# A change to a kernel

A Trainium2 kernel in Tile. Each change is traced through the code before it is run; then its result is given, and at the end why.

## The inputs

From the reference program:

~~~python
kernel_name = 'mk_xattn_ffn_d1_seqx_r4_2eec75'
~~~

The reference program's inputs, by name, type and shape:

~~~text
x: float32 [32, 128, 512]
ctx_2048: float32 [32, 128, 512]
L0_xattn_Wq: float32 [128, 128]
L0_xattn_bq: float32 [128]
L0_xattn_Wk: float32 [128, 128]
L0_xattn_bk: float32 [128]
L0_xattn_Wv: float32 [128, 128]
L0_xattn_bv: float32 [128]
L0_xattn_Wo: float32 [128, 128]
L0_xattn_bo: float32 [128]
L0_ffn_w_gate: float32 [2048, 512]
L0_ffn_w_up: float32 [2048, 512]
L0_ffn_w_down: float32 [512, 2048]
~~~

## The kernel

This version passes the check below. Parts that the changes do not touch are left out, as marked.

~~~python
import heapq
from contextlib import ExitStack
import numpy as np
import concourse.bass as bass
import concourse.tile as tile
from concourse import mybir
from concourse._compat import with_exitstack
F32 = mybir.dt.float32
FR = mybir.dt.float32r
BF = mybir.dt.bfloat16
F8 = mybir.dt.float8e4
AF = mybir.ActivationFunctionType
ALU = mybir.AluOpType
AX = mybir.AxisListType
PSUM = bass.MemoryType.PSUM
DRAM = bass.MemoryType.DRAM
MAGIC = 12582912.0
EPS = 1e-5
CFG = {
    "a": 17509.3,
    "a2": 9932.1,
    "a3": 18519.2,
# ... lines 23 to 56 left out
RINGS = {
    "xt": 2, "ct": 2, "cv": 2, "ln": 1, "R": 1, "RR": 1, "X": 1, "va": 3, "xd": 3, "qk": 4,
    "pS": 1, "pT": 1, "P": 5, "pa": 1, "U": 2, "N": 1, "xr": 1, "RB": 1, "x1": 4, "l2": 1,
    "xq": 1, "xqT": 2, "pf": 3, "z0": 2, "z1": 1, "hl": 2, "y": 1, "yq": 2, "ot": 1,
}
class Plan:
    LAT = {"pe": 0.2, "act": 0.2, "dve": 0.15, "pool": 0.15, "sp": 0.0}
    TABLE = 1.28
    DMA = (0.45, 0.65, 1.3)
    TURN = 0.1
    COLD = 0.1
    MODE = {"full": 0, "fast": 0, "half": 1, "cols": 2}
    def __init__(self, nc, rings, cfg):
        self.nc = nc
        self.free = dict.fromkeys(("pe", "act", "dve", "pool", "sp", "dma"), 0.0)
        self.port = {"dve": 0.0, "pool": 0.0}
# ... lines 73 to 76 left out
        self.now = 0.0
        self.done = 0.0
        self.eng = None
        self.table = None
        self.mode = 0
        self.locked = False
        self.tail = 0
    def put(self, ring, n=1):
        for _ in range(n):
            heapq.heappush(self.slots[ring], self.now)
    def mark(self, *key):
        self.marks[key] = self.now
    def add(self, name, gen):
        self.tasks.append([self.cfg[name], 0.0, None, gen, name, 0.0, None, 0.0])
    def step(self, t):
        self.now = max(t[1], t[7] + self.LAT[t[6]]) if t[6] else t[1]
# ... lines 93 to 123 left out
    def start(self, t, e):
# ... lines 125 to 129 left out
        if e == "pe":
            turn = self.MODE[k or "full"] != self.mode
            if turn:
                s = max(s, self.free[e] + self.TURN)
            if k in ("half", "fast") and (turn or s > self.free[e] + 0.1):
                s += self.COLD
        elif e == "pool":
            s = max(s, self.port["dve"])
        elif k == "port":
# ... lines 139 to 195 left out
):
    nc = tc.nc
    NB, C, T = x.shape
    NI = wgt.shape[1] // 128
    const = ctx.enter_context(tc.tile_pool(name="const", bufs=1))
    wts = ctx.enter_context(tc.tile_pool(name="wts", bufs=1))
    xp = ctx.enter_context(tc.tile_pool(name="xp", bufs=2))
    rp = ctx.enter_context(tc.tile_pool(name="rp", bufs=1))
    sp = ctx.enter_context(tc.tile_pool(name="sp", bufs=1))
    pp = ctx.enter_context(tc.tile_pool(name="pp", bufs=RINGS["P"]))
    op = ctx.enter_context(tc.tile_pool(name="op", bufs=1))
    sm = ctx.enter_context(tc.tile_pool(name="sm", bufs=2))
    fp = ctx.enter_context(tc.tile_pool(name="fp", bufs=1))
    ch = ctx.enter_context(tc.tile_pool(name="ch", bufs=2))
    x1p = ctx.enter_context(tc.tile_pool(name="x1p", bufs=RINGS["x1"]))
    dr = ctx.enter_context(tc.tile_pool(name="dr", bufs=3, space=DRAM))
    ps_s = ctx.enter_context(tc.tile_pool(name="ps_s", bufs=1, space=PSUM))
    ps_t = ctx.enter_context(tc.tile_pool(name="ps_t", bufs=1, space=PSUM))
    ps_a = ctx.enter_context(tc.tile_pool(name="ps_a", bufs=1, space=PSUM))
    ps_f = ctx.enter_context(tc.tile_pool(name="ps_f", bufs=3, space=PSUM))
    MHALF = const.tile([128, 1], F32, name="MHALF")
    nc.vector.memset(MHALF, -0.5)
    ones = const.tile([128, 128], F32, name="ones")
    nc.vector.memset(ones, 1.0)
    MAG = const.tile([128, 1], F32, name="MAG")
    nc.vector.memset(MAG, MAGIC)
    NMAG = const.tile([128, 1], F32, name="NMAG")
    nc.vector.memset(NMAG, -MAGIC)
    zeros = const.tile([128, 1], F32, name="zeros")
    nc.vector.memset(zeros, 0.0)
    vas = []
    for i in range(3):
        va = const.tile([128, 4, 8, 32], F32, name=f"va{i}")
        nc.gpsimd.memset(va[:, :, :, 16:32], 1.0)
        vas.append(va)
    qss = [sp.tile([128, 2, T], FR, name=f"qs{i}") for i in range(4)]
    kss = [sp.tile([128, 2, T], FR, name=f"ks{i}") for i in range(4)]
    CW = const.tile([128, 387], F32, name="CW")
    WQ, WK, WVT, BRP, MASK = CW[:, 0:128], CW[:, 128:256], CW[:, 256:384], CW[:, 384:386], CW[:, 386:387]
    CM = const.tile([128, 386], F32, name="CM")
    EYE, WOT, HADF, BVO = CM[:, 0:128], CM[:, 128:256], CM[:, 256:384], CM[:, 384:386]
    ROPE = const.tile([128, 2, T], F32, name="ROPE")
    COS, SIN = ROPE[:, 0, :], ROPE[:, 1, :]
    HAD = const.tile([128, 128], FR, name="HAD")
    BO = const.tile([128, 1], F32, name="BO")
    E = {"pe": nc.tensor, "act": nc.scalar, "dve": nc.vector, "pool": nc.gpsimd}
    WGQ = wts.tile([128, 4, NI * 128], F8, name="WGQ")
    WUQ = wts.tile([128, 4, NI * 128], F8, name="WUQ")
    WDQ = wts.tile([128, NI, 512], F8, name="WDQ")
    SW = const.tile([128, 3], F32, name="SW")
    p = Plan(nc, RINGS, CFG)
    p.tail = NB - 2
    st = [dict() for _ in range(NB)]
    NU = 2 * NB
    def s_const():
# ... lines 251 to 260 left out
        pb = ps_f.tile([128, 512], F32, name="pf")
# ... lines 262 to 266 left out
    def s_init():
        yield "on", "cw"
        z = zeros[:, :, None].to_broadcast([128, 2, T])
        for i in range(4):
            yield ("dve", "pool"), (1.13, 1.4), "port"
            E[p.eng].tensor_scalar(kss[i], z, MASK, None, ALU.add)
            p.mark("ks", i)
    SC = const.tile([128, 3], F32, name="SC")
    acc = const.tile([128, 12], F32, name="acc")
# ... lines 276 to 280 left out
    WT = {}
    WR = ("z0", "z1", "z0", "y")
    def s_w():
        for n in range(24):
            m, k = divmod(n % 12, 4)
            src = srcs[m][0][k]
            yield "get", WR[n % 4]
            yield "dma", 2.9
            w = fp.tile([128, 2048], F32, name=WR[n % 4], bufs=2 if WR[n % 4] == "z0" else 1)
            nc.sync.dma_start(out=w.rearrange("p (j i) -> p j i", j=4) if m == 2 else w, in_=src)
            WT[n] = w
            p.marks["w", n] = p.done
            p.now = p.done - 2.9
    def s_w1():
# ... lines 295 to 305 left out
        pw = ps_f.tile([128, 512], F32, name="pf")
# ... lines 307 to 315 left out
    def s_w2():
        yield "on", "sw"
        for n in range(12, 24):
            m, k = divmod(n % 12, 4)
            yield "on", "w", n
            yield ("pool", "dve"), (2.7, 1.25)
            w = WT[n]
            E[p.eng].tensor_scalar(w, w, SC[:, m : m + 1], MAGIC, ALU.mult, ALU.add)
            p.mark("w2", n)
    def s_w3():
        for n in range(12, 24):
            yield "on", "w2", n
            yield "dve", 1.2
            w = WT[n]
            nc.vector.tensor_scalar(w, w, MAGIC - 1.0, MAGIC + 1.0, ALU.max, ALU.min)
            p.mark("w3", n)
    def s_w4():
        for n in range(12, 24):
            m, k = divmod(n % 12, 4)
            yield "on", "w3", n
            yield "act", 1.95
            nc.scalar.activation(srcs[m][1][:, k, :], WT.pop(n), AF.Identity, bias=NMAG, saturate=False)
            p.put(WR[n % 4])
            if k == 3:
                p.mark("wr", m)
    def ln_stats(src, g):
        yield "dve", 0.6
        bs = sm.tile([128, 6], F32, name=g + "bs")
        nc.vector.bn_stats(bs, src)
        yield "dve", 0.08
        mv = sm.tile([128, 2], F32, name=g + "mv")
        nc.vector.bn_aggr(mv, bs)
        yield "dve", 0.14
        r = sm.tile([128, 1], F32, name=g + "rstd")
        nc.vector.tensor_scalar(r, mv[:, 1:2], EPS, None, ALU.add)
        yield "pool", 0.52
        r2 = sm.tile([128, 1], F32, name=g + "rstd2")
        nc.gpsimd.tensor_tensor(r2, r, MHALF, ALU.pow)
        yield "dve", 0.2
        nm = sm.tile([128, 1], F32, name=g + "nm")
        nc.vector.tensor_scalar(nm, mv[:, 0:1], r2, -1.0, ALU.mult, ALU.mult)
        return nm, r2
    def s_load():
        for b in range(NB):
# ... lines 360 to 365 left out
            s["x"] = xp.tile([128, T], F32, name="xt")
            nc.sync.dma_start(out=s["x"], in_=x[b])
            yield "dma", 0.73
            s["c"] = xp.tile([128, T], F32, name="ct")
            nc.sync.dma_start(out=s["c"], in_=cx[b])
            p.marks["ld", b] = p.done
    def proj(ps, r, ct, ln):
        for dh in range(2):
            w = bass.ds(64 * r + 32 * dh, 32)
            nc.tensor.matmul(ps[64 * dh + 32 : 64 * dh + 64, :], WK[:, w], ct, start=True, stop=True)
            nc.tensor.matmul(ps[64 * dh : 64 * dh + 32, :], WQ[:, w], ln, start=True, stop=True)
    def s_a():
        for b in range(NB):
# ... lines 379 to 382 left out
            nm, r = yield from ln_stats(xt, "a")
            yield "get", "ln"
            yield "act", 0.59
            ln = xp.tile([128, T], F32, name="ln", bufs=1)
# ... lines 387 to 390 left out
    def s_a2():
        for b in range(NB):
# ... lines 393 to 398 left out
            yield "get", "pf"
            yield "pe", 0.98, "cols"
            pr = ps_f.tile([128, 512], F32, name="pf")
            proj(pr, 0, ct, ln)
            yield "get", "R"
            yield "act", 0.585
            R = rp.tile([128, T], F32, name="R")
            nc.scalar.activation(R, pr, AF.Identity, bias=BRP[:, 0:1])
# ... lines 407 to 409 left out
            RR = rp.tile([128, T], F32, name="RR")
            nc.sync.dma_start(out=RR[0:64, :], in_=R[64:128, :])
            yield "dma", 0.4, 0.56
            nc.sync.dma_start(out=RR[64:128, :], in_=R[0:64, :])
            p.marks["rr", b] = p.done
            yield "get", "pf"
            yield "pe", 0.98, "cols"
            pq = ps_f.tile([128, 512], F32, name="pf")
            proj(pq, 1, ct, ln)
            p.put("ln")
            p.put("ct")
            yield "get", "X"
            yield "act", 0.585
            X = rp.tile([128, 4, T], FR, name="X")
            nc.scalar.activation(X[:, 1, :], pq, AF.Identity, bias=BRP[:, 1:2])
# ... lines 425 to 432 left out
            xd = s["xd"] = dr.tile([8, 128, T], FR, name="xd")
# ... lines 434 to 439 left out
    def s_v():
        for b in range(NB):
# ... lines 442 to 446 left out
            yield "get", "pf"
            yield "pe", 0.94
            pv = ps_f.tile([128, 512], F32, name="pf")
            for kt in range(4):
                nc.tensor.matmul(
                    pv[:, bass.ts(kt, 128)], ct[:, bass.ts(kt, 128)], WVT, start=True, stop=True
                )
            p.put("cv")
            yield "get", "va"
            yield "act", 0.48
            nc.scalar.copy(
                vas[b % 3].rearrange("p k h d -> p (k h) d")[:, :, 0:16],
# ... lines 459 to 462 left out
    def s_a3():
        for b in range(NB):
# ... lines 465 to 467 left out
            R, RR, X = s["R"]
# ... lines 469 to 515 left out
    SQ = {}
    def s_mpe():
        for u in range(NU):
# ... lines 519 to 521 left out
            for n in range(8):
# ... lines 523 to 526 left out
                ps = ps_s.tile([128, 2, 512], F32, name="pS")
# ... lines 528 to 532 left out
    def s_mdve():
        for u in range(NU):
            M = sm.tile([128, 16], F32, name="M")
# ... lines 536 to 545 left out
    def s_mfin():
        for u in range(NU):
# ... lines 548 to 552 left out
            M = SQ.pop(u)
# ... lines 554 to 556 left out
            pm = ps_f.tile([128, 512], F32, name="pf")
            nc.tensor.transpose(pm[0:16, 0:128], M, EYE)
            yield "act", 0.2
            mT = sm.tile([16, 2, 128], FR, name="mT")
# ... lines 561 to 565 left out
            md = dr.tile([2, 4, 512], FR, name="md")
# ... lines 567 to 574 left out
    TQ = {}
    def s_epe():
        for u in range(NU):
# ... lines 578 to 580 left out
            for n in range(8):
# ... lines 582 to 585 left out
                ps = ps_t.tile([128, 2, 512], F32, name="pT")
# ... lines 587 to 592 left out
    def s_eact():
        for u in range(NU):
            for n in range(8):
                yield "at", 0.5 * u + n / 16
                yield "get", "P"
                yield "on", "t", u, n
                yield "act", 0.86, "exp"
                P = pp.tile([128, 2, T], F32, name="P")
                nc.scalar.activation(P, TQ[u, n], AF.Exp, scale=0.25)
                TQ[u, n] = P
                p.put("pT")
                p.mark("p", u, n)
    def s_eav():
        for u in range(NU):
            b, hf = divmod(u, 2)
            va = vas[b % 3]
            yield "on", "va", b
            yield "get", "pa"
            for kt in range(4):
                yield "at", 0.5 * u + kt / 8
                yield "on", "p", u, 2 * kt + 1
                yield "pe", 0.98, "cols"
                if kt == 0:
                    av = ps_a.tile([128, 512], F32, name="pav")
                for t in range(2):
                    P = TQ.pop((u, 2 * kt + t))
                    for e in range(2):
                        h = 2 * t + e
                        nc.tensor.matmul(
                            av[32 * h : 32 * h + 32, :],
                            va[:, kt, 4 * hf + h, :],
                            P[:, e],
                            start=(kt == 0),
                            stop=(kt == 3),
                        )
                p.put("P", 2)
            if hf:
                p.put("va")
            TQ[u] = av
            p.mark("av", u)
    def s_u():
        for u in range(NU):
# ... lines 635 to 639 left out
            if hf == 0:
                st[b]["ud"] = dr.tile([2, 128, T], F32, name="ud")
            U = op.tile([128, T], F32, name="U", bufs=2)
# ... lines 643 to 649 left out
    def s_o():
        for b in range(NB):
# ... lines 652 to 657 left out
            sc = sm.tile([128, 32], F32, name="sc")
# ... lines 659 to 662 left out
            N = op.tile([128, T], F32, name="N")
# ... lines 664 to 666 left out
            xr = op.tile([128, T], F32, name="xr")
# ... lines 668 to 671 left out
            rc = sm.tile([128, 32], F32, name="rc")
            nc.vector.reciprocal(rc, sc)
            yield "dma", 0.1
            rd = dr.tile([8, T], F32, name="rd")
# ... lines 676 to 679 left out
            RB = op.tile([128, T], F32, name="RB")
# ... lines 681 to 692 left out
            po = ps_f.tile([128, 512], F32, name="pf")
# ... lines 694 to 696 left out
            x1 = x1p.tile([128, T], F32, name="x1")
# ... lines 698 to 702 left out
    def s_o2():
        for b in range(NB):
# ... lines 705 to 708 left out
            nm, r = yield from ln_stats(x1, "o")
            yield "get", "l2"
            yield "act", 0.59
            l2 = xp.tile([128, T], F32, name="l2", bufs=1)
            nc.scalar.activation(l2, x1, AF.Identity, bias=nm, scale=r)
            yield "dve", 0.6
            ax = sm.tile([128, 1], F32, name="ax")
# ... lines 716 to 719 left out
            sx = sm.tile([128, 1], F32, name="sx")
            nc.vector.reciprocal(sx, ax)
            yield "get", "xq"
            yield "dve", 0.35, "port"
            nc.vector.tensor_scalar(l2, l2, sx, MAGIC, ALU.mult, ALU.add)
            yield "dve", 0.34, "port"
            xq = xp.tile([128, T], BF, name="xq", bufs=1)
            nc.vector.tensor_scalar(xq, l2, -MAGIC, 127.0, ALU.add, ALU.min)
            p.put("l2")
            yield "get", "xqT"
            yield "dma", 0.5, 1.23
            xqT = fp.tile([128, 4, 128], BF, name="xqT", bufs=2)
# ... lines 732 to 737 left out
            yield "dve", 0.2
            tk = sm.tile([128, 1], F32, name="tk", bufs=4)
            nc.vector.tensor_scalar(tk, ax, SW[:, 0:1], None, ALU.mult)
            cu = sm.tile([128, 1], F32, name="cu", bufs=4)
            s["tk"], s["cu"] = tk, cu
            nc.vector.tensor_scalar(cu, ax, SW[:, 1:2], (1.0 / np.sqrt(NI * 128)).item(), ALU.mult, ALU.mult)
            p.mark("o", b)
    def ffn_mm(ps, xqT, W, c):
        for k in range(4):
            nc.tensor.matmul(ps, xqT[:, k, :], W[:, k, bass.ts(c, 512)], start=(k == 0), stop=(k == 3))
    F = {}
    def s_gpe():
        for b in range(NB):
            s = st[b]
            yield "at", b
            yield "on", "o", b
            if b == 0:
                yield "on", "wr", 0
            yield "get", "z0"
            for c in range(4):
                yield "get", "pf"
                yield "pe", 0.864
                F["g", b, c] = ps_f.tile([128, 512], F32, name="pf")
                ffn_mm(F["g", b, c], s["xqT"], WGQ, c)
                p.mark("g", b, c)
            p.mark("gm", b)
    def s_gact():
        for b in range(NB):
            s = st[b]
            yield "at", b
            yield "on", "g", b, 1
            for c in range(4):
                yield "on", "g", b, c
                yield "act", 0.585, "silu", c < 3
                if c == 0:
                    s["z"] = fp.tile([128, 2048], F32, name="z0", bufs=2)
                nc.scalar.activation(s["z"][:, bass.ts(c, 512)], F.pop(("g", b, c)), AF.Silu, scale=s["tk"])
                p.put("pf")
                p.mark("gate", b, c)
    def s_upe():
        for b in range(NB):
            s = st[b]
            yield "at", b
            yield "on", "gm", b
            if b == 0:
                yield "on", "wr", 1
            for c in (0, 2, 1, 3):
                yield "get", "pf"
                yield "pe", 0.864
                F["u", b, c] = ps_f.tile([128, 512], F32, name="pf")
                ffn_mm(F["u", b, c], s["xqT"], WUQ, c)
                p.mark("u", b, c)
            p.put("xqT")
    def s_udve():
        for b in range(NB):
            yield "at", b
            for c in (0, 2, 1, 3):
                yield "on", "gate", b, c
                yield "on", "u", b, c
                yield "dve", 0.602
                zc = st[b]["z"][:, bass.ts(c, 512)]
                nc.vector.tensor_tensor(zc, zc, F.pop(("u", b, c)), ALU.mult)
                p.put("pf")
                p.mark("up", b, c)
    def s_bf(hf):
        for b in range(NB):
            yield "at", b
            yield "on", "up", b, 2
            if hf == 0:
                yield "get", "z1"
                st[b]["z1"] = fp.tile([128, 2048], F32, name="z1")
                p.mark("z1", b)
            else:
                yield "on", "z1", b
            src, dst = st[b]["z"], st[b]["z1"]
            yield "on", "up", b, hf
            yield "on", "up", b, hf + 2
            for i, w in enumerate((1024, 512, 256, 128)):
                n = 1024 // w
                a = src.rearrange("p (n x w) -> p n x w", x=2, w=w)
                d = dst.rearrange("p (n x w) -> p n x w", x=2, w=w)
                if n == 1:
                    u = (slice(None), 0, slice(None), slice(512 * hf, 512 * hf + 512))
                else:
                    u = (slice(None), slice(n // 2 * hf, n // 2 * hf + n // 2), slice(None), slice(None))
                av, dv = a[u], d[u]
                ix = lambda v, k: v[:, k] if n == 1 else v[:, :, k]
                for k, o in enumerate((ALU.add, ALU.subtract)):
                    yield ("pool", "dve"), (1.24, 0.602), "port"
                    E[p.eng].tensor_tensor(ix(dv, k), ix(av, 0), ix(av, 1), o)
                if i == 0:
                    p.mark("b0", b, hf)
                    yield "on", "b0", b, 1 - hf
                src, dst = dst, src
            p.mark("bf", b, hf)
            if hf:
                yield "on", "bf", b, 0
                p.put("z1")
    def s_zt():
        for b in range(NB):
            yield "at", b
            for c in range(4):
                yield "on", "bf", b, c // 2
                yield "get", "hl"
                yield "get", "pf"
                yield "pe", 0.44
                ps = ps_f.tile([128, 4, 128], F32, name="pf")
                for i in range(4):
                    nc.tensor.transpose(ps[:, i, :], st[b]["z"][:, bass.ts(4 * c + i, 128)], EYE)
                F["z", b, c] = ps
                p.mark("zt", b, c)
            p.put("z0")
    def s_hi():
        for b in range(NB):
            yield "at", b
            for c in range(4):
                yield "on", "zt", b, c
                yield "act", 0.48
                t = ch.tile([128, 4, 128], FR, name="hi")
                nc.scalar.copy(t, F["z", b, c])
                F["hi", b, c] = t
                p.mark("hi", b, c)
    def s_lo():
        for b in range(NB):
            yield "at", b
            for c in range(4):
                yield "on", "hi", b, c
                yield "dve", 0.602
                t = ch.tile([128, 4, 128], FR, name="lo")
                nc.vector.tensor_tensor(t, F.pop(("z", b, c)), F["hi", b, c].bitcast(F32), ALU.subtract)
                F["lo", b, c] = t
                p.put("pf")
                p.mark("lo", b, c)
    def s_hm():
        for b in range(NB):
            yield "at", b
            for c in range(4):
                yield "on", "lo", b, c
                if c == 0:
                    yield "get", "y"
                yield "get", "pf"
                yield "pe", 0.47, "fast"
                ps = ps_f.tile([128, 4, 128], F32, name="pf")
                h, t = F.pop(("hi", b, c)), F.pop(("lo", b, c))
                nc.tensor.matmul(ps, HAD, h, start=True, stop=False)
                nc.tensor.matmul(ps, HAD, t, start=False, stop=True)
                F["y", b, c] = ps
                p.put("hl")
                p.mark("hm", b, c)
    def s_yv():
        for b in range(NB):
            yield "at", b
            for c in range(4):
                yield "on", "hm", b, c
                yield "act", 0.48
                if c == 0:
                    st[b]["y"] = fp.tile([128, NI, 128], F32, name="y")
                y = st[b]["y"]
                nc.scalar.copy(y[:, 4 * c : 4 * c + 4], F.pop(("y", b, c)))
                p.put("pf")
                p.mark("yv", b, c)
    def s_am():
        for b in range(NB):
            s = st[b]
            yield "at", b
            for h in range(2):
                yield "on", "yv", b, 2 * h + 1
                yield "dve", 1.88
                if h == 0:
                    ya = sm.tile([128, 2, 128], F32, name="ya", bufs=1)
                nc.vector.tensor_reduce(
                    ya[:, h],
                    s["y"][:, 8 * h : 8 * h + 8].rearrange("p j t -> p t j"),
                    AX.X,
                    ALU.max,
                    apply_absolute_value=True,
                )
            yield "get", "pf"
            yield "pe", 0.12
            ps = ps_f.tile([128, 512], F32, name="pf")
            for h in range(2):
                nc.tensor.transpose(ps[:, bass.ts(h, 128)], ya[:, h], EYE)
            yield "dve", 0.33
            yc = sm.tile([128, 1], F32, name="yc", bufs=3)
            yr = sm.tile([128, 1], F32, name="yr", bufs=3)
            nc.vector.tensor_reduce(yc, ps[:, 0:256], AX.X, ALU.max)
            p.put("pf")
            yield "dve", 0.08
            nc.vector.tensor_scalar(yc, yc, s["cu"], EPS, ALU.mult, ALU.max)
            yield "dve", 0.08
            nc.vector.tensor_scalar(yc, yc, 1.0 / 128.0, None, ALU.mult)
            yield "dve", 0.08
            nc.vector.reciprocal(yr, yc)
            yield "dve", 0.08
            nc.vector.tensor_scalar(yr, yr, s["cu"], None, ALU.mult)
            yield "act", 0.27
            yb = sm.tile([128, 128], F32, name="yb", bufs=1)
            nc.scalar.activation(yb, ones, AF.Identity, scale=yr)
            yield "get", "pf"
            yield "pe", 0.06
            pb = ps_f.tile([128, 512], F32, name="pf")
            nc.tensor.transpose(pb[:, 0:128], yb, EYE)
            yield "act", 0.16
            YB = sm.tile([128, 1, 128], F32, name="YB", bufs=1)
            nc.scalar.copy(YB[:, 0], pb[:, 0:128])
            p.put("pf")
            s["yc"], s["YB"] = yc, YB
            p.mark("had", b)
            yield "dve", 0.08
            nc.vector.tensor_scalar(yc, yc, SW[:, 2:3], None, ALU.mult)
    def s_q():
        for b in range(NB):
            yield "at", b
            yield "on", "had", b
            for hf in range(2):
                yield ("pool", "dve"), (2.33, 1.14), "port"
                y = st[b]["y"][:, 8 * hf : 8 * hf + 8]
                E[p.eng].tensor_tensor(y, y, st[b]["YB"].to_broadcast([128, 8, 128]), ALU.mult)
                p.mark("q", b, hf)
    def s_q1():
        for b in range(NB):
            yield "at", b
            for hf in range(2):
                yield "on", "q", b, hf
                yield "act", 1.05
                y = st[b]["y"][:, 8 * hf : 8 * hf + 8]
                nc.scalar.activation(y, y, AF.Identity, bias=MAG)
                p.mark("q1", b, hf)
    def s_q2():
        for b in range(NB):
# ... lines 968 to 970 left out
            for hf in range(2):
                yield "on", "q1", b, hf
                yield "dve", 0.6, "port"
                if hf == 0:
                    s["yq"] = fp.tile([128, NI, 128], BF, name="yq", bufs=RINGS["yq"])
                w = slice(8 * hf, 8 * hf + 8)
                nc.vector.tensor_scalar(s["yq"][:, w], s["y"][:, w], -MAGIC, 127.0, ALU.add, ALU.min)
                p.mark("yq", b, hf)
            p.put("y")
    def s_dn():
        for b in range(NB):
            s = st[b]
            yield "at", b
            yield "on", "yq", b, 0
            if b == 0:
                yield "on", "wr", 2
            yield "get", "pf"
            ps = ps_f.tile([128, 512], F32, name="pf")
            for g in range(4):
                if g == 2:
                    yield "on", "yq", b, 1
                yield "pe", 0.864
                for j in range(4 * g, 4 * g + 4):
                    nc.tensor.matmul(ps, s["yq"][:, j, :], WDQ[:, j, :], start=(j == 0), stop=(j == NI - 1))
            p.put("yq")
            yield "get", "ot"
            yield "dve", 0.66
            ot = op.tile([128, T], F32, name="ot")
            nc.vector.scalar_tensor_tensor(ot, ps, s["yc"], s["x1"], ALU.mult, ALU.add)
            p.put("pf")
            p.put("x1")
            yield "dma", 0.73
            nc.sync.dma_start(out=out[b], in_=ot)
            p.now = p.done
            p.put("ot")
# ... lines 1006 to 1016 left out
_INS = ["x", "cx", "cw", "cm", "wgt", "wut", "wdt", "rope"]
def _layout(i):
    f = np.float32
    a = {k: np.asarray(v) for k, v in i.items()}
    T = a["x"].shape[2]
    def rows(w, d0):
        w = w.reshape(2, 4, 16, -1)[:, :, d0 : d0 + 8].reshape(2, 4, 2, 4, -1)
        return w.transpose(2, 0, 3, 1, 4).reshape(64, -1)
# ... lines 1025 to 1028 left out
    mask = np.zeros((128, 1), f)
    mask[[48, 49, 112, 113]] = -1.0
# ... lines 1031 to 1042 left out
    c8 = np.tile(np.repeat(co, 4, 0), (2, 1))
    s8 = np.tile(np.repeat(si, 4, 0), (2, 1))
    r["rope"] = np.stack([np.tile(c8, (4, 1)), np.concatenate([-s8, -s8, s8, s8], 0)], 1)
    return {k: np.ascontiguousarray(r[k], dtype=f) for k in _INS}
def kernel(**inputs):
    import concourse.bacc as _bacc
    import concourse.tile as _tile
    from concourse.bass_utils import run_bass_kernel_spmd as _run
    arrays = _layout(inputs)
    nc = _bacc.Bacc("TRN2", target_bir_lowering=False, num_devices=1)
    args = [nc.dram_tensor(k, v.shape, F32, kind="ExternalInput").ap() for k, v in arrays.items()]
    args.append(nc.dram_tensor("out", arrays["x"].shape, F32, kind="ExternalOutput").ap())
    with _tile.TileContext(nc) as tc:
        xattn_ffn(tc, *args)
    r = _run(nc, [arrays], core_ids=[0])
    return r.results[0]["out"]
~~~

## The check

Each version is built for the chip and then run in the instruction-level simulator with its race detector on. The run must end, and the outputs must be finite and agree with the reference within bounds. A version can fail by a data race, a semaphore race, a deadlock, NaN or inf, wrong values, a read of memory that it has not written, or a refusal by the build. The simulator fills memory that was never written with NaN and refuses most reads of bytes that still belong to an earlier tile. Tile gives a tile its slot at its first write; tiles of one tag take their slots in the order in which the code first writes them, while other ready work may be reordered; a deadlock over slots is found when the kernel is built.

## Change 1, to the kernel above

~~~diff
--- before.py
+++ after.py
@@ -55,14 +55,14 @@
     "pen": 3.1,
 }
 RINGS = {
-    "xt": 2, "ct": 2, "cv": 2, "ln": 1, "R": 1, "RR": 1, "X": 1, "va": 3, "xd": 3, "qk": 4,
-    "pS": 1, "pT": 1, "P": 5, "pa": 1, "U": 2, "N": 1, "xr": 1, "RB": 1, "x1": 4, "l2": 1,
-    "xq": 1, "xqT": 2, "pf": 3, "z0": 2, "z1": 1, "hl": 2, "y": 1, "yq": 2, "ot": 1,
+    "xt": 2, "ct": 2, "cv": 2, "ln": 1, "R": 1, "RR": 1, "X": 1, "va": 2, "xd": 3, "qk": 4,
+    "pS": 1, "pT": 1, "P": 5, "pa": 1, "U": 2, "N": 1, "xr": 1, "RB": 1, "x1": 3, "l2": 1,
+    "xq": 1, "xqT": 2, "pf": 1, "pg": 1, "z0": 2, "z1": 1, "hl": 1, "y": 1, "yq": 1, "ot": 1,
 }
 class Plan:
-    LAT = {"pe": 0.2, "act": 0.2, "dve": 0.15, "pool": 0.15, "sp": 0.0}
-    TABLE = 1.28
-    DMA = (0.45, 0.65, 1.3)
+    LAT = {"pe": 0.22, "act": 0.16, "dve": 0.15, "pool": 0.15, "sp": 0.0}
+    TABLE = 1.41
+    DMA = (0.45, 0.65, 2.0)
     TURN = 0.1
     COLD = 0.1
     MODE = {"full": 0, "fast": 0, "half": 1, "cols": 2}
@@ -129,10 +129,8 @@
         k = r[2] if len(r) > 2 else None
         if e == "pe":
             turn = self.MODE[k or "full"] != self.mode
-            if turn:
-                s = max(s, self.free[e] + self.TURN)
-            if k in ("half", "fast") and (turn or s > self.free[e] + 0.1):
-                s += self.COLD
+            cold = self.COLD if k in ("half", "fast") else 0.0
+            s = max(s + cold, self.free[e] + (self.TURN + cold if turn else 0.0))
         elif e == "pool":
             s = max(s, self.port["dve"])
         elif k == "port":
@@ -206,13 +204,14 @@
     op = ctx.enter_context(tc.tile_pool(name="op", bufs=1))
     sm = ctx.enter_context(tc.tile_pool(name="sm", bufs=2))
     fp = ctx.enter_context(tc.tile_pool(name="fp", bufs=1))
-    ch = ctx.enter_context(tc.tile_pool(name="ch", bufs=2))
+    ch = ctx.enter_context(tc.tile_pool(name="ch", bufs=RINGS["hl"]))
     x1p = ctx.enter_context(tc.tile_pool(name="x1p", bufs=RINGS["x1"]))
     dr = ctx.enter_context(tc.tile_pool(name="dr", bufs=3, space=DRAM))
     ps_s = ctx.enter_context(tc.tile_pool(name="ps_s", bufs=1, space=PSUM))
     ps_t = ctx.enter_context(tc.tile_pool(name="ps_t", bufs=1, space=PSUM))
     ps_a = ctx.enter_context(tc.tile_pool(name="ps_a", bufs=1, space=PSUM))
-    ps_f = ctx.enter_context(tc.tile_pool(name="ps_f", bufs=3, space=PSUM))
+    ps_g = ctx.enter_context(tc.tile_pool(name="ps_g", bufs=1, space=PSUM))
+    ps_f = ctx.enter_context(tc.tile_pool(name="ps_f", bufs=1, space=PSUM))
     MHALF = const.tile([128, 1], F32, name="MHALF")
     nc.vector.memset(MHALF, -0.5)
     ones = const.tile([128, 128], F32, name="ones")
@@ -221,17 +220,20 @@
     nc.vector.memset(MAG, MAGIC)
     NMAG = const.tile([128, 1], F32, name="NMAG")
     nc.vector.memset(NMAG, -MAGIC)
+    MAG7 = const.tile([128, 1], F32, name="MAG7")
+    nc.vector.memset(MAG7, MAGIC + 127.0)
     zeros = const.tile([128, 1], F32, name="zeros")
     nc.vector.memset(zeros, 0.0)
     vas = []
-    for i in range(3):
+    for i in range(RINGS["va"]):
         va = const.tile([128, 4, 8, 32], F32, name=f"va{i}")
         nc.gpsimd.memset(va[:, :, :, 16:32], 1.0)
         vas.append(va)
     qss = [sp.tile([128, 2, T], FR, name=f"qs{i}") for i in range(4)]
     kss = [sp.tile([128, 2, T], FR, name=f"ks{i}") for i in range(4)]
-    CW = const.tile([128, 387], F32, name="CW")
+    CW = const.tile([128, 388], F32, name="CW")
     WQ, WK, WVT, BRP, MASK = CW[:, 0:128], CW[:, 128:256], CW[:, 256:384], CW[:, 384:386], CW[:, 386:387]
+    NEGC = CW[:, 387:388]
     CM = const.tile([128, 386], F32, name="CM")
     EYE, WOT, HADF, BVO = CM[:, 0:128], CM[:, 128:256], CM[:, 256:384], CM[:, 384:386]
     ROPE = const.tile([128, 2, T], F32, name="ROPE")
@@ -239,10 +241,14 @@
     HAD = const.tile([128, 128], FR, name="HAD")
     BO = const.tile([128, 1], F32, name="BO")
     E = {"pe": nc.tensor, "act": nc.scalar, "dve": nc.vector, "pool": nc.gpsimd}
-    WGQ = wts.tile([128, 4, NI * 128], F8, name="WGQ")
-    WUQ = wts.tile([128, 4, NI * 128], F8, name="WUQ")
+    WGQ = wts.tile([128, 4, NI * 128], BF, name="WGQ")
+    WUQ = wts.tile([128, 4, NI * 128], BF, name="WUQ")
     WDQ = wts.tile([128, NI, 512], F8, name="WDQ")
     SW = const.tile([128, 3], F32, name="SW")
+    ob = const.tile([128, 1], BF, name="ob")
+    nc.vector.memset(ob, 1.0)
+    NEG = const.tile([2, 128], BF, name="NEG")
+    CS = const.tile([2, 512], BF, name="CS")
     p = Plan(nc, RINGS, CFG)
     p.tail = NB - 2
     st = [dict() for _ in range(NB)]
@@ -266,6 +272,8 @@
         p.mark("bo")
     def s_init():
         yield "on", "cw"
+        yield "dve", 0.2
+        nc.vector.tensor_scalar(NEG, ones[0:2, :], NEGC[0:2], None, ALU.mult)
         z = zeros[:, :, None].to_broadcast([128, 2, T])
         for i in range(4):
             yield ("dve", "pool"), (1.13, 1.4), "port"
@@ -336,8 +344,30 @@
             yield "act", 1.95
             nc.scalar.activation(srcs[m][1][:, k, :], WT.pop(n), AF.Identity, bias=NMAG, saturate=False)
             p.put(WR[n % 4])
-            if k == 3:
+            if k == 3 and m < 2:
                 p.mark("wr", m)
+        yield "get", "y"
+        yield "get", "pf"
+        yield "pe", 3.5
+        pc = ps_f.tile([128, 512], F32, name="pf")
+        for j in range(NI):
+            nc.tensor.matmul(pc[0:1, :], ob, WDQ[:, j, :], start=(j == 0), stop=(j == NI - 1))
+        yield "dve", 0.6
+        w = fp.tile([128, 2048], F32, name="y")
+        ca, cb = w[0:1, 0:512], w[0:1, 512:1024].bitcast(BF).rearrange("p (a f) -> p a f", a=2)
+        nc.vector.tensor_scalar(ca, pc[0:1, :], 1.0 / 64.0, MAGIC, ALU.mult, ALU.add)
+        yield "dve", 0.6, "port"
+        nc.vector.tensor_scalar(cb[:, 0], ca, -MAGIC, None, ALU.add)
+        yield "dve", 0.6, "port"
+        nc.vector.tensor_scalar(ca, ca, -MAGIC, -64.0, ALU.add, ALU.mult)
+        yield "dve", 0.6
+        nc.vector.tensor_tensor(cb[:, 1], pc[0:1, :], ca, ALU.add)
+        p.put("pf")
+        yield "dma", 0.1
+        nc.sync.dma_start(out=CS, in_=cb)
+        p.now = p.done
+        p.put("y")
+        p.mark("wr", 2)
     def ln_stats(src, g):
         yield "dve", 0.6
         bs = sm.tile([128, 6], F32, name=g + "bs")
@@ -382,7 +412,7 @@
             xt = s["x"]
             nm, r = yield from ln_stats(xt, "a")
             yield "get", "ln"
-            yield "act", 0.59
+            yield "act", 0.78
             ln = xp.tile([128, T], F32, name="ln", bufs=1)
             nc.scalar.activation(ln, xt, AF.Identity, bias=nm, scale=r)
             p.put("xt")
@@ -396,11 +426,11 @@
             ct, ln = s["c"], s["ln"]
             if b == 0:
                 yield "on", "cw"
+            yield "get", "R"
             yield "get", "pf"
             yield "pe", 0.98, "cols"
             pr = ps_f.tile([128, 512], F32, name="pf")
             proj(pr, 0, ct, ln)
-            yield "get", "R"
             yield "act", 0.585
             R = rp.tile([128, T], F32, name="R")
             nc.scalar.activation(R, pr, AF.Identity, bias=BRP[:, 0:1])
@@ -412,13 +442,13 @@
             yield "dma", 0.4, 0.56
             nc.sync.dma_start(out=RR[64:128, :], in_=R[0:64, :])
             p.marks["rr", b] = p.done
+            yield "get", "X"
             yield "get", "pf"
             yield "pe", 0.98, "cols"
             pq = ps_f.tile([128, 512], F32, name="pf")
             proj(pq, 1, ct, ln)
             p.put("ln")
             p.put("ct")
-            yield "get", "X"
             yield "act", 0.585
             X = rp.tile([128, 4, T], FR, name="X")
             nc.scalar.activation(X[:, 1, :], pq, AF.Identity, bias=BRP[:, 1:2])
@@ -444,6 +474,7 @@
             ct = st[b]["c"]
             if b == 0:
                 yield "on", "cw"
+            yield "get", "va"
             yield "get", "pf"
             yield "pe", 0.94
             pv = ps_f.tile([128, 512], F32, name="pf")
@@ -452,10 +483,9 @@
                     pv[:, bass.ts(kt, 128)], ct[:, bass.ts(kt, 128)], WVT, start=True, stop=True
                 )
             p.put("cv")
-            yield "get", "va"
             yield "act", 0.48
             nc.scalar.copy(
-                vas[b % 3].rearrange("p k h d -> p (k h) d")[:, :, 0:16],
+                vas[b % RINGS["va"]].rearrange("p k h d -> p (k h) d")[:, :, 0:16],
                 pv.rearrange("p (kh d) -> p kh d", d=16),
             )
             p.put("pf")
@@ -596,7 +626,7 @@
                 yield "at", 0.5 * u + n / 16
                 yield "get", "P"
                 yield "on", "t", u, n
-                yield "act", 0.86, "exp"
+                yield "act", 0.92, "exp"
                 P = pp.tile([128, 2, T], F32, name="P")
                 nc.scalar.activation(P, TQ[u, n], AF.Exp, scale=0.25)
                 TQ[u, n] = P
@@ -605,7 +635,7 @@
     def s_eav():
         for u in range(NU):
             b, hf = divmod(u, 2)
-            va = vas[b % 3]
+            va = vas[b % RINGS["va"]]
             yield "on", "va", b
             yield "get", "pa"
             for kt in range(4):
@@ -708,7 +738,7 @@
             x1 = s["x1"]
             nm, r = yield from ln_stats(x1, "o")
             yield "get", "l2"
-            yield "act", 0.59
+            yield "act", 0.75
             l2 = xp.tile([128, T], F32, name="l2", bufs=1)
             nc.scalar.activation(l2, x1, AF.Identity, bias=nm, scale=r)
             yield "dve", 0.6
@@ -720,11 +750,14 @@
             sx = sm.tile([128, 1], F32, name="sx")
             nc.vector.reciprocal(sx, ax)
             yield "get", "xq"
-            yield "dve", 0.35, "port"
-            nc.vector.tensor_scalar(l2, l2, sx, MAGIC, ALU.mult, ALU.add)
-            yield "dve", 0.34, "port"
+            yield "get", "pf"
+            yield "act", 0.75
+            w = ps_f.tile([128, 512], F32, name="pf")
+            nc.scalar.activation(w, l2, AF.Identity, bias=MAG, scale=sx)
+            yield "dve", 0.6
             xq = xp.tile([128, T], BF, name="xq", bufs=1)
-            nc.vector.tensor_scalar(xq, l2, -MAGIC, 127.0, ALU.add, ALU.min)
+            nc.vector.tensor_scalar(xq, w, -MAGIC, 127.0, ALU.add, ALU.min)
+            p.put("pf")
             p.put("l2")
             yield "get", "xqT"
             yield "dma", 0.5, 1.23
@@ -735,17 +768,30 @@
             p.put("xq")
             if b == 0:
                 yield "on", "sw"
-            yield "dve", 0.2
+            yield "dve", 0.14
             tk = sm.tile([128, 1], F32, name="tk", bufs=4)
             nc.vector.tensor_scalar(tk, ax, SW[:, 0:1], None, ALU.mult)
+            yield "dve", 0.14
             cu = sm.tile([128, 1], F32, name="cu", bufs=4)
             s["tk"], s["cu"] = tk, cu
             nc.vector.tensor_scalar(cu, ax, SW[:, 1:2], (1.0 / np.sqrt(NI * 128)).item(), ALU.mult, ALU.mult)
             p.mark("o", b)
-    def ffn_mm(ps, xqT, W, c):
-        for k in range(4):
-            nc.tensor.matmul(ps, xqT[:, k, :], W[:, k, bass.ts(c, 512)], start=(k == 0), stop=(k == 3))
+    HALF = (slice(0, 64), slice(64, 128))
+    def ffn_mm(ps, xqT, W, hf):
+        for r in range(2):
+            for k in range(4):
+                for j in range(2):
+                    h = HALF[j ^ r]
+                    nc.tensor.matmul(
+                        ps[:, j],
+                        xqT[h, k, :],
+                        W[h, k, bass.ts(hf + 2 * j, 512)],
+                        start=(r == 0 and k == 0),
+                        stop=(r == 1 and k == 3),
+                    )
     F = {}
+    def zpair(z, hf):
+        return z.rearrange("p (j h c) -> p h j c", j=2, h=2)[:, hf]
     def s_gpe():
         for b in range(NB):
             s = st[b]
@@ -754,26 +800,25 @@
             if b == 0:
                 yield "on", "wr", 0
             yield "get", "z0"
-            for c in range(4):
-                yield "get", "pf"
-                yield "pe", 0.864
-                F["g", b, c] = ps_f.tile([128, 512], F32, name="pf")
-                ffn_mm(F["g", b, c], s["xqT"], WGQ, c)
-                p.mark("g", b, c)
+            for hf in range(2):
+                yield "get", "pg"
+                yield "pe", 1.73, "half"
+                F["g", b, hf] = ps_g.tile([128, 2, 512], F32, name="pg")
+                ffn_mm(F["g", b, hf], s["xqT"], WGQ, hf)
+                p.mark("g", b, hf)
             p.mark("gm", b)
     def s_gact():
         for b in range(NB):
             s = st[b]
             yield "at", b
-            yield "on", "g", b, 1
-            for c in range(4):
-                yield "on", "g", b, c
-                yield "act", 0.585, "silu", c < 3
-                if c == 0:
+            for hf in range(2):
+                yield "on", "g", b, hf
+                yield "act", 0.96, "silu", hf == 0
+                if hf == 0:
                     s["z"] = fp.tile([128, 2048], F32, name="z0", bufs=2)
-                nc.scalar.activation(s["z"][:, bass.ts(c, 512)], F.pop(("g", b, c)), AF.Silu, scale=s["tk"])
-                p.put("pf")
-                p.mark("gate", b, c)
+                nc.scalar.activation(zpair(s["z"], hf), F.pop(("g", b, hf)), AF.Silu, scale=s["tk"])
+                p.put("pg")
+                p.mark("gate", b, hf)
     def s_upe():
         for b in range(NB):
             s = st[b]
@@ -781,28 +826,28 @@
             yield "on", "gm", b
             if b == 0:
                 yield "on", "wr", 1
-            for c in (0, 2, 1, 3):
-                yield "get", "pf"
-                yield "pe", 0.864
-                F["u", b, c] = ps_f.tile([128, 512], F32, name="pf")
-                ffn_mm(F["u", b, c], s["xqT"], WUQ, c)
-                p.mark("u", b, c)
+            for hf in range(2):
+                yield "get", "pg"
+                yield "pe", 1.73, "half"
+                F["u", b, hf] = ps_g.tile([128, 2, 512], F32, name="pg")
+                ffn_mm(F["u", b, hf], s["xqT"], WUQ, hf)
+                p.mark("u", b, hf)
             p.put("xqT")
     def s_udve():
         for b in range(NB):
             yield "at", b
-            for c in (0, 2, 1, 3):
-                yield "on", "gate", b, c
-                yield "on", "u", b, c
-                yield "dve", 0.602
-                zc = st[b]["z"][:, bass.ts(c, 512)]
-                nc.vector.tensor_tensor(zc, zc, F.pop(("u", b, c)), ALU.mult)
-                p.put("pf")
-                p.mark("up", b, c)
+            for hf in range(2):
+                yield "on", "gate", b, hf
+                yield "on", "u", b, hf
+                yield "dve", 1.13
+                zc = zpair(st[b]["z"], hf)
+                nc.vector.tensor_tensor(zc, zc, F.pop(("u", b, hf)), ALU.mult)
+                p.put("pg")
+                p.mark("up", b, hf)
     def s_bf(hf):
         for b in range(NB):
             yield "at", b
-            yield "on", "up", b, 2
+            yield "on", "up", b, 0
             if hf == 0:
                 yield "get", "z1"
                 st[b]["z1"] = fp.tile([128, 2048], F32, name="z1")
@@ -811,7 +856,6 @@
                 yield "on", "z1", b
             src, dst = st[b]["z"], st[b]["z1"]
             yield "on", "up", b, hf
-            yield "on", "up", b, hf + 2
             for i, w in enumerate((1024, 512, 256, 128)):
                 n = 1024 // w
                 a = src.rearrange("p (n x w) -> p n x w", x=2, w=w)
@@ -836,72 +880,82 @@
     def s_zt():
         for b in range(NB):
             yield "at", b
-            for c in range(4):
-                yield "on", "bf", b, c // 2
+            for c in range(2):
+                yield "on", "bf", b, c
                 yield "get", "hl"
-                yield "get", "pf"
-                yield "pe", 0.44
-                ps = ps_f.tile([128, 4, 128], F32, name="pf")
-                for i in range(4):
-                    nc.tensor.transpose(ps[:, i, :], st[b]["z"][:, bass.ts(4 * c + i, 128)], EYE)
+                yield "get", "pg"
+                yield "pe", 0.88, "half"
+                ps = ps_g.tile([128, 8, 128], F32, name="pg")
+                for r in range(2):
+                    for i in range(4):
+                        for j in range(2):
+                            h = HALF[j ^ r]
+                            k = 4 * j + i
+                            nc.tensor.transpose(ps[:, k, h], st[b]["z"][h, bass.ts(8 * c + k, 128)], EYE[h, h])
                 F["z", b, c] = ps
                 p.mark("zt", b, c)
             p.put("z0")
     def s_hi():
         for b in range(NB):
             yield "at", b
-            for c in range(4):
+            for c in range(2):
                 yield "on", "zt", b, c
-                yield "act", 0.48
-                t = ch.tile([128, 4, 128], FR, name="hi")
+                yield "act", 0.86
+                t = ch.tile([128, 8, 128], FR, name="hi")
                 nc.scalar.copy(t, F["z", b, c])
                 F["hi", b, c] = t
                 p.mark("hi", b, c)
     def s_lo():
         for b in range(NB):
             yield "at", b
-            for c in range(4):
+            for c in range(2):
                 yield "on", "hi", b, c
-                yield "dve", 0.602
-                t = ch.tile([128, 4, 128], FR, name="lo")
+                yield "dve", 1.13
+                t = ch.tile([128, 8, 128], FR, name="lo")
                 nc.vector.tensor_tensor(t, F.pop(("z", b, c)), F["hi", b, c].bitcast(F32), ALU.subtract)
                 F["lo", b, c] = t
-                p.put("pf")
+                p.put("pg")
                 p.mark("lo", b, c)
     def s_hm():
         for b in range(NB):
             yield "at", b
-            for c in range(4):
+            for c in range(2):
                 yield "on", "lo", b, c
                 if c == 0:
                     yield "get", "y"
-                yield "get", "pf"
-                yield "pe", 0.47, "fast"
-                ps = ps_f.tile([128, 4, 128], F32, name="pf")
-                h, t = F.pop(("hi", b, c)), F.pop(("lo", b, c))
-                nc.tensor.matmul(ps, HAD, h, start=True, stop=False)
-                nc.tensor.matmul(ps, HAD, t, start=False, stop=True)
+                yield "get", "pg"
+                yield "pe", 0.94, "half"
+                ps = ps_g.tile([128, 8, 128], F32, name="pg")
+                v = F.pop(("hi", b, c)), F.pop(("lo", b, c))
+                for r in range(2):
+                    for k in range(2):
+                        for j in range(2):
+                            h = HALF[j ^ r]
+                            w = slice(4 * j, 4 * j + 4)
+                            nc.tensor.matmul(
+                                ps[:, w], HAD[h, :], v[k][h, w], start=(r == 0 and k == 0), stop=(r == 1 and k == 1)
+                            )
                 F["y", b, c] = ps
                 p.put("hl")
                 p.mark("hm", b, c)
     def s_yv():
         for b in range(NB):
             yield "at", b
-            for c in range(4):
+            for c in range(2):
                 yield "on", "hm", b, c
-                yield "act", 0.48
+                yield "act", 0.86
                 if c == 0:
                     st[b]["y"] = fp.tile([128, NI, 128], F32, name="y")
                 y = st[b]["y"]
-                nc.scalar.copy(y[:, 4 * c : 4 * c + 4], F.pop(("y", b, c)))
-                p.put("pf")
+                nc.scalar.copy(y[:, 8 * c : 8 * c + 8], F.pop(("y", b, c)))
+                p.put("pg")
                 p.mark("yv", b, c)
     def s_am():
         for b in range(NB):
             s = st[b]
             yield "at", b
             for h in range(2):
-                yield "on", "yv", b, 2 * h + 1
+                yield "on", "yv", b, h
                 yield "dve", 1.88
                 if h == 0:
                     ya = sm.tile([128, 2, 128], F32, name="ya", bufs=1)
@@ -944,7 +998,7 @@
             s["yc"], s["YB"] = yc, YB
             p.mark("had", b)
             yield "dve", 0.08
-            nc.vector.tensor_scalar(yc, yc, SW[:, 2:3], None, ALU.mult)
+            nc.vector.tensor_scalar(yc, yc, SW[:, 2:3], -1.0, ALU.mult, ALU.mult)
     def s_q():
         for b in range(NB):
             yield "at", b
@@ -970,11 +1024,11 @@
             yield "get", "yq"
             for hf in range(2):
                 yield "on", "q1", b, hf
-                yield "dve", 0.6, "port"
+                yield "act", 1.05
                 if hf == 0:
                     s["yq"] = fp.tile([128, NI, 128], BF, name="yq", bufs=RINGS["yq"])
                 w = slice(8 * hf, 8 * hf + 8)
-                nc.vector.tensor_scalar(s["yq"][:, w], s["y"][:, w], -MAGIC, 127.0, ALU.add, ALU.min)
+                nc.scalar.activation(s["yq"][:, w], s["y"][:, w], AF.Relu, bias=MAG7, scale=-1.0)
                 p.mark("yq", b, hf)
             p.put("y")
     def s_dn():
@@ -986,12 +1040,13 @@
                 yield "on", "wr", 2
             yield "get", "pf"
             ps = ps_f.tile([128, 512], F32, name="pf")
-            for g in range(4):
-                if g == 2:
+            for g in range(2):
+                if g:
                     yield "on", "yq", b, 1
-                yield "pe", 0.864
-                for j in range(4 * g, 4 * g + 4):
-                    nc.tensor.matmul(ps, s["yq"][:, j, :], WDQ[:, j, :], start=(j == 0), stop=(j == NI - 1))
+                yield "pe", 1.73 + 0.22 * g
+                for j in range(8 * g, 8 * g + 8):
+                    nc.tensor.matmul(ps, s["yq"][:, j, :], WDQ[:, j, :], start=(j == 0), stop=False)
+            nc.tensor.matmul(ps, NEG, CS, start=False, stop=True)
             p.put("yq")
             yield "get", "ot"
             yield "dve", 0.66
@@ -1026,8 +1081,9 @@
     wq, wk = (np.concatenate([rows(a["L0_xattn_W" + n], d) for d in (0, 8)]).T for n in "qk")
     bq, bk = a["L0_xattn_bq"], a["L0_xattn_bk"]
     b = [np.stack([rows(z, d).reshape(2, 32) for z in (bq, bk)], 1).reshape(128) for d in (0, 8)]
-    mask = np.zeros((128, 1), f)
-    mask[[48, 49, 112, 113]] = -1.0
+    mask = np.zeros((128, 2), f)
+    mask[[48, 49, 112, 113], 0] = -1.0
+    mask[0:2, 1] = -127.0 * 64.0, -127.0
     r["cw"] = np.concatenate([wq, wk, a["L0_xattn_Wv"].T, np.stack(b, 1), mask], 1)
     h = np.ones((1, 1), f)
     while h.shape[0] < 128:
~~~

### Trace

1. Hunks in order.
 - RINGS and Plan: `va` 2, `x1` 3, `pf` 1, new `pg` 1, `hl` 1, `yq` 1, with new latency constants.
 - `start`: PE timing only.
 - Pools: `ch` bufs 1, new `ps_g`, `ps_f` bufs 1.
 - Constants: `MAG7`, `vas` of 2, `CW` 388 wide with `NEGC`, WGQ and WUQ in BF, `ob`, `NEG`, `CS`.
 - `s_init`: writes `NEG`.
 - `s_w4`: column sums of WDQ into `CS` through tags `pf` and `y`.
 - `s_a2`, `s_v`: `get R`, `get X` and `get va` move ahead of `get pf`; `s_eav` indexes by the ring.
 - `s_o2`: the rounding goes through PSUM.
 - `ffn_mm`, `s_gpe`, `s_gact`, `s_upe`, `s_udve`, `s_zt`, `s_hi`, `s_lo`, `s_hm`, `s_yv`: two-bank `pg` tiles and 64-row halves.
 - `s_am`: sign flip. `s_q2`: Relu. `s_dn`: a correcting matmul. `_layout`: a second mask column.

2. PSUM space. `pS` [128,2,512] F32 is 4096 bytes, 2 banks; `pT` 2; `pav` 1; `pg` 2; `pf` 1. The total is exactly 8 banks.

3. SBUF space in bytes per partition, from the printed tile lines.
 - const: va 8192, ROPE 4096, CW 1552, CM 1544, CS 1024, ones and HAD 512 each, NEG 256, small ones about 500: about 18200.
 - wts: 16384 + 16384 + 8192 = 40960.
 - xp: 4096 + 4096 + 2048 + 2048 + 1024 = 13312.
 - rp: 12288. sp: 8 × 4096 = 32768. pp: 20480. op: 12288.
 - - sm: mT 2048, ya 1024, yb and YB 512 each, others about 1850: about 5950.
 - fp: 16384 + 8192 + 8192 + 2048 + 4096 = 38912. ch: 8192. x1p: 6144.
 The sum is about 209500, against about 208 KiB. It fits by more than 3 KiB.

4. Does the Relu form compute the same product? With `y = MAGIC + q`, `AF.Relu, bias=MAG7, scale=-1.0` gives max(127 − q, 0) = 127 − min(q, 127). MAGIC + 127 = 12583039 is an fp32 integer. The scale divides the maximum by 128, so q ≥ −128 and the result is at most 255, exact in bf16. The sum is 127·S − Σqw, S being a column sum of WDQ. `NEG` holds −8128 and −127, both exact in bf16. `CS` row 0 is round(S/64), at most 32 in size; row 1 is S − 64·round, within ±32. The product is −127·S, leaving −Σqw, and `SW[:, 2:3], -1.0` restores the sign. Every term is an exact integer in fp32.

5. Who writes `NEG`? `NEGC[0:2]` is column 387, filled by `mask[0:2, 1]`; widths 128·3 + 2 + 2 = 388 agree with `CW`. The CW load is left out; `yield "on", "cw"` precedes the `NEG` write. `MASK` stays at column 386.

6. `s_w4` tail. It takes `y` after its own puts, then `pf`; 16 matmuls with `ob` write pc[0:1]. `ca` is w[0:1, 0:512] and `cb` the next 512 words as 1024 bf16, viewed [1,2,512]; they are disjoint. `cb[:, 0]` reads `ca` before it becomes −64·round, and `cb[:, 1]` adds that to pc. All bytes of `cb` are written before the DMA. Both DMA sides are BF, so no cast on the SP queue. The destination is [2,512] and the source [1,2,512]: 1024 elements each, partition in dim 0 on both sides. Whether the builder wants equal ranks, the Trainium skill does not say; this stays a residual doubt.

7. Do the 64-row halves collide in a bank? `HALF[j ^ r]`: for r=0, bank 0 takes rows 0–63 and bank 1 rows 64–127; for r=1 they swap. The PSUM page of the Trainium skill warns that different row tiles must not write one bank at once. At the seam the order is A (bank 0, low), B (bank 1, high), C (bank 0, high). C uses B's row group, so it streams only after B; A was issued before B with the same length. The TensorE page states that matmuls start and complete in program order. A's last write therefore precedes C's first by the pipeline, and likewise bank 1's next write follows A's row group. `s_zt` (64 columns) and `s_hm` repeat this pattern with equal lengths.

8. Accumulation flags. In `ffn_mm`, each j is its own bank; `start` falls at r=0,k=0 and `stop` at r=1,k=3: 8 matmuls per bank, one group per bank. `s_hm` has 4 per bank with the same shape. The transposes in `s_zt` accumulate nothing; each writes its own 64 columns, and both halves cover all of ps[:, k, :]. The identity `EYE[h, h]` starts on the same partitions as z[h].

9. Indices. `zpair` gives columns 512·hf + 1024·j, matching weights `bass.ts(hf + 2 * j, 512)`. Stage 0 of `s_bf(hf)` reads exactly these two blocks after `"up", b, hf`; later stages stay inside one 1024 half after `b0` of both. `s_zt` c reads half c. `hi`/`lo` hold 8 blocks, `y[:, 8 * c : 8 * c + 8]` follows, and `s_am` h waits `"yv", b, h`.

10. Deadlock with one slot each of `pg`, `pf`, `hl`. In b=0: g0, gate, g1, gate, u0, up, u1, up, zt0 (holds hl, pg), lo frees pg, hm0 takes `y` then pg and frees hl, yv frees pg, then zt1. No holder of pg waits for another ring. hm(b) holding hl waits for `y`, freed by `s_q2(b-1)`, which waits for `yq` from `s_dn(b-2)`; that needs `pf`. Does a `pf` holder wait on `y`? `s_dn` holding pf waits only for `"yq", b, 1` (ACT work already past `had`) and `ot`. `s_o2` takes `xq` first. `s_a2` and `s_v` now take R, X and va first. `s_w4` takes `y` before `pf`. No printed cycle; `s_mfin`, `s_o`, `s_const` and `s_w1` are partly left out.

11. `vas` reuse at b=2 writes va0. `get va` needs a put from `s_eav`, placed after the last matmul of b=0, so the write is emitted behind those reads and Tile orders it. Columns 16:32 of ones are set for both buffers.

12. `s_o2`: `w` in PSUM is fp32, written by ScalarE with the `[128,1]` scale `sx`, and read by VectorE alone. One fused rounding replaces two, a shift only at ties. `xqT` in BF meets BF weights holding −1, 0, 1.

13. Weighing. Arithmetic, space, flags and slot orders close on the printed lines. The riskiest new access is the second row half writing a bank the first half wrote, closed by `h = HALF[j ^ r]` with in-order matmuls. The `CS` DMA rank and the left-out `pf` users remain. The forecast is that the version should pass.

Verdict before the run: it passes the check (chance of passing: 73 in 100).

### Result

The version failed with a data race.

~~~text
PsumBankConflict: PSUM bank conflict (core 0): PE WRITE(pg_1325) and the earlier PE WRITE(pg_1325) both use PSUM bank 5, partitions 0-31, and nothing orders them: the earlier instruction is PE instruction #429 and engine PE is only synchronized with PE instructions through #407. PSUM collision: two Tensor Engine matmuls from different row tiles (stationary operands at SBUF partitions 0 and 64, tiling mode 64x128) write the same PSUM bank quadrant (partitions 0-127 and 0-127) without ordering. The PE array runs different row tiles of one tiling mode concurrently; on trn2 this is NRT error 1004 (PSUM_COLLISION) at 4 or more fp32 columns per matmul and silently wrong sums at 1-2 columns.
Prior Instruction I-1332 :  PE Matmult out=[dt.float32@pg_1325_set:[[1024, 128], [1, 512]]] in=[dt.bfloat16@WGQ_134_set+6144:[[8192, 64], [1, 512]], dt.bfloat16@xqT_1250_set+384:[[512, 64], [1, 128]]] start_tensor_calc=False stop_tensor_calc=False tile_size=(64, 128) tile_position=(0, 0) ldweights=False 
Current Instruction I-1334 :  PE Matmult out=[dt.float32@pg_1325_set:[[1024, 128], [1, 512]]] in=[dt.bfloat16@WGQ_134_set+524288:[[8192, 64], [1, 512]], dt.bfloat16@xqT_1250_set+32768:[[512, 64], [1, 128]]] start_tensor_calc=False stop_tensor_calc=False tile_size=(64, 128) tile_position=(64, 0) ldweights=False 
~~~

## Trying a fix

The earlier write, I-1332, is in `ffn_mm` at r=0, k=3, j=0: WGQ+6144 = 3·2048, rows 0-63. The current one, I-1334, is r=1, k=0, j=0: WGQ+524288 = 64·8192, rows 64-127. Both write `ps[:, 0]`, bank 5. Only I-1333, for the other bank, lies between them. PE is synchronized with itself through #407, not #429, and queue order does not separate row tiles. `h = HALF[j ^ r]` set this off; `s_zt` and `s_hm` repeat it. A repair can supply either a completion wait or an explicit drain at each swap, or a single row tile per bank. In `ffn_mm` and `s_hm`, separate banks per half would need another addition and, for the same two output banks at once, more PSUM, and all 8 banks are taken. Contracting all 128 rows in one instruction needs neither and keeps the two-bank `pg` tiles.

~~~diff
--- before.py
+++ after.py
@@ -777,17 +777,14 @@
             nc.vector.tensor_scalar(cu, ax, SW[:, 1:2], (1.0 / np.sqrt(NI * 128)).item(), ALU.mult, ALU.mult)
             p.mark("o", b)
-    HALF = (slice(0, 64), slice(64, 128))
     def ffn_mm(ps, xqT, W, hf):
-        for r in range(2):
-            for k in range(4):
-                for j in range(2):
-                    h = HALF[j ^ r]
-                    nc.tensor.matmul(
-                        ps[:, j],
-                        xqT[h, k, :],
-                        W[h, k, bass.ts(hf + 2 * j, 512)],
-                        start=(r == 0 and k == 0),
-                        stop=(r == 1 and k == 3),
-                    )
+        for k in range(4):
+            for j in range(2):
+                nc.tensor.matmul(
+                    ps[:, j],
+                    xqT[:, k, :],
+                    W[:, k, bass.ts(hf + 2 * j, 512)],
+                    start=(k == 0),
+                    stop=(k == 3),
+                )
     F = {}
     def zpair(z, hf):
@@ -887,10 +884,6 @@
                 yield "pe", 0.88, "half"
                 ps = ps_g.tile([128, 8, 128], F32, name="pg")
-                for r in range(2):
-                    for i in range(4):
-                        for j in range(2):
-                            h = HALF[j ^ r]
-                            k = 4 * j + i
-                            nc.tensor.transpose(ps[:, k, h], st[b]["z"][h, bass.ts(8 * c + k, 128)], EYE[h, h])
+                for k in range(8):
+                    nc.tensor.transpose(ps[:, k, :], st[b]["z"][:, bass.ts(8 * c + k, 128)], EYE)
                 F["z", b, c] = ps
                 p.mark("zt", b, c)
@@ -928,12 +921,8 @@
                 ps = ps_g.tile([128, 8, 128], F32, name="pg")
                 v = F.pop(("hi", b, c)), F.pop(("lo", b, c))
-                for r in range(2):
-                    for k in range(2):
-                        for j in range(2):
-                            h = HALF[j ^ r]
-                            w = slice(4 * j, 4 * j + 4)
-                            nc.tensor.matmul(
-                                ps[:, w], HAD[h, :], v[k][h, w], start=(r == 0 and k == 0), stop=(r == 1 and k == 1)
-                            )
+                for k in range(2):
+                    for j in range(2):
+                        w = slice(4 * j, 4 * j + 4)
+                        nc.tensor.matmul(ps[:, w], HAD, v[k][:, w], start=(k == 0), stop=(k == 1))
                 F["y", b, c] = ps
                 p.put("hl")
~~~

Every `pg` bank is now written by full-row instructions, so no two row tiles meet there. Sums keep one group per bank: four matmuls in `ffn_mm`, two in `s_hm`. Each transpose fills one 128-column block. Tiles, slots and space stay as they were, and the "half" labels only steer the plan. A later fault could still show in the Relu form, the `CS` copy, or the two-row matmul with `NEG`; their arithmetic closes, so passing is likely. Chance of passing: 84 in 100.

The patched version passed the check.

The run confirms that full-height operands in `ffn_mm`, `s_zt` and `s_hm` pass together; the last two were not tested alone, and the patched version was not run on a chip. The patch cures the fault: each `pg` bank now has one row tile. It gives up the overlap of half-height tiles and keeps the rest of the change. The number I-1333 is inferred from the loop, not printed. The four "half" labels on `pg` work left in place, in `s_gpe`, `s_upe`, `s_zt` and `s_hm`, no longer describe it and should be mended.

## Why change 1 failed

The rule that decides the case is in the message and on the PSUM page of the Trainium skill: different row tiles may not access one PSUM bank at the same time, and software must order them. Before the change `ffn_mm` and the transposes in `s_zt` took full-height operands, and `s_hm` the full `HAD`, so one row tile wrote each bank. A chip could be harmed: the PSUM page measured an error for such writes at four or more columns, and these have 512. This seam, with a matmul between, was not run on a chip.

The trace in hindsight. Step 7 reached the seam and the right rule, then closed it wrongly: "A's last write therefore precedes C's first by the pipeline". It took "start and complete in program order" as the required synchronization, although the rule it cites in the same step leaves the ordering of row tiles to software, and the printed loops contain no wait between r=0 and r=1. The row tiles follow from `xqT[h, k, :]`, so they were visible before the run. The step's clause on bank 1 fails as well: the next write there shares a row group with A, which wrote bank 0, and not with B, whose bank it reuses.

Step 13 repeats the error: `h = HALF[j ^ r]` is named as the closing line, yet it creates the conflict.

The counts of banks and of matmuls per bank hold on recount. The doubt about the `CS` copy is settled: the patched version keeps that line and passed.

To carry over. When a matmul or transpose is split by partition ranges of its stationary operand, list which row tiles write each PSUM bank quadrant; two different ones of one tiling mode in one bank quadrant need a real wait or an explicit drain between them, or separate banks, and TensorE queue order does not close it.
